# A change to a kernel

A Trainium2 kernel in Tile for eight cores. Each change is traced through the code before it is run; then its result is given, and at the end why.

## The inputs

From the reference program:

~~~python
kernel_name = 'mk_conv_seq_d2_conv_nchw512_8b27bb'
~~~

The reference program's inputs, by name, type and shape, before any split over the cores:

~~~text
x: bfloat16 [1, 512, 64, 64]
L0_conv_gn_w: bfloat16 [512]
L0_conv_gn_b: bfloat16 [512]
L0_conv_wq: bfloat16 [512, 512]
L0_conv_bq: bfloat16 [512]
L0_conv_wk: bfloat16 [512, 512]
L0_conv_bk: bfloat16 [512]
L0_conv_wv: bfloat16 [512, 512]
L0_conv_bv: bfloat16 [512]
L0_conv_wo: bfloat16 [512, 512]
L0_conv_bo: bfloat16 [512]
L1_conv_w_qkv: bfloat16 [1536, 512]
L1_conv_w_dw: bfloat16 [1536, 1, 5, 5]
L1_conv_w_pw: bfloat16 [192, 8, 8]
L1_conv_w_proj: bfloat16 [512, 1024]
L1_conv_bn_gamma: bfloat16 [512]
L1_conv_bn_beta: bfloat16 [512]
~~~

## The kernel

This version passes the check below. Parts that the changes do not touch are left out, as marked.

~~~python
import math
import ml_dtypes
import numpy as np
import concourse.bass as bass
from concourse import mybir
AX = ("core_a", "core_b", "hbm")
F32 = mybir.dt.float32
BF = mybir.dt.bfloat16
I32 = mybir.dt.int32
ACTF = mybir.ActivationFunctionType
OP = mybir.AluOpType
AXL = mybir.AxisListType
ENG = mybir.EngineType
RS2 = 1.0 / math.sqrt(2.0)
NCH = 8
PITCH = 66
FL = 808
FLS = (808, 932)
NORM_LIMIT = 339.0
NVH = 8
NWARM = 16
NXA = 5
# ... lines 23 to 37 left out
def _const_table():
    p = np.arange(128)
    ident = np.eye(128)
    m1 = ((p[:, None] % 64) // 16 == (p[None, :] % 64) // 16) / 32.0
    m2 = (p[:, None] % 64 == p[None, :] % 64) / 2.0
    mask8 = (p[:, None] % 64) // 8 == np.arange(64)[None, :] // 8
    maskh = (p[:, None] // 8) % 4 == np.arange(4)[None, :]
    nmask = p[:, None] // 32 == np.arange(32)[None, :] % 4
    m8 = p[:, None] // 8 == p[None, :] // 8
    i64 = p[:, None] % 64 == np.arange(64)[None, :]
    rb = 0.5 * ((p[:, None] % 32) // 2 == np.arange(128)[None, :] // 8)
    return np.concatenate([ident, m1, m2, mask8, maskh, nmask, m8, i64, rb], axis=1).astype(ml_dtypes.bfloat16)
def kernel(tc, ins, outs):
# ... lines 51 to 57 left out
    CW = ctab_np.shape[1]
    main = tc.sbuf_pool(name="main", bufs=1)
    with main as mp:
        def T(shape, dt, name):
            return mp.tile(shape, dt, name=name)
# ... lines 63 to 68 left out
        QT = T([128, 4096], BF, "QT")
        KT = T([128, 4096], BF, "KT")
# ... lines 71 to 75 left out
        X4 = [T([128, 6, FLS[i]], BF, f"X4{i}") for i in range(2)]
        x1l = T([128, 4, 512], BF, "x1l")
        ufs = T([128, 4, 1], F32, "ufs")
        pj = T([128, 2, 4, 256], BF, "pj")
        BD = T([128, 128], BF, "BD")
        DEN = T([128, 32], BF, "DEN")
        eps15 = T([128, 1], F32, "eps15")
        QALL = T([128, 4096], BF, "QALL")
        wqkvT = T([128, 4, 192], BF, "wqkvT")
        Fm = T([128, 4, 192], BF, "Fm")
        WoT = T([128, 4, 4, 128], BF, "WoT")
        wprojT = T([128, 8, 512], BF, "wprojT")
        WC = T([128, 6, 9, 32], BF, "WC")
        xb = T([128, 4, 512], BF, "xb")
        call = T([128, 4, 5], F32, "call")
        vm64 = T([64, 1], F32, "vm64")
# ... lines 92 to 103 left out
        stata = T([128, 8, 4, 2], F32, "stata")
        identb = cst[:, 0:128]
        M1 = cstf[:, 0:128]
        M2 = cstf[:, 128:256]
# ... lines 108 to 112 left out
        RBC = cst[:, 676:804]
# ... lines 114 to 116 left out
        def Gp(h, s):
            g, k = (s // 2, s % 2) if h == 0 else (2, s)
            return Gh[g][:, 2048 * k:2048 * k + 2048].rearrange("p (r c) -> p r c", r=8)
        with tc.collective(
            replica_groups=groups, sems=17,
            shared_outs=[call[:], vma[:], attn_all[:], KT[:], x_all[:], stata[:], V_sb[:], QKraw[:]],
        ) as cc:
            sem_st, sem_ag, sem_a2a, sem_bn, sem_g, sem_vm = (
                cc.sems[0], cc.sems[1:9], (cc.sems[9], cc.sems[16]), cc.sems[10], cc.sems[11:15], cc.sems[15])
            with tc.sbuf_pool(name="head", bufs=1) as hp, \
                    tc.psum_pool(name="hps", bufs=2) as pp:
                def F(n, name):
                    return hp.tile([128, n], F32, name=name)
                xs = hp.tile([128, 2048], BF, name="xs")
                gw = hp.tile([128, 2], BF, name="gw")
# ... lines 132 to 136 left out
                wqk_sb = hp.tile([128, 512], BF, name="wqk_sb")
                wv_sb = hp.tile([64, 512], BF, name="wv_sb")
                bqk = hp.tile([128, 1], BF, name="bqk")
                bvc = hp.tile([64, 1], BF, name="bvc")
# ... lines 141 to 150 left out
                def load_x(c):
                    nc.gpsimd.dma_start(out=x_all[:, :, 512 * c:512 * c + 512], in_=xv[:, :, 512 * c:512 * c + 512])
                with tc.manual_schedule(engines={ENG.PE, ENG.Activation, ENG.DVE, ENG.Pool}):
# ... lines 154 to 158 left out
                    R = F(11, "R")
                    wt = F(4, "wt")
                    st = hp.tile([128, 4, 6], F32, name="st")
# ... lines 162 to 182 left out
                    def colsel(t, s):
                        return t.rearrange("o (q s) -> o s q", s=4)[:, s]
                    wqkT = hp.tile([128, 4, 128], BF, name="wqkT")
                    wvT = hp.tile([128, 4, 64], BF, name="wvT")
                    psg = pp.tile([128, 12], F32, name="psg", tag="sm")
                    nc.tensor.matmul(psg[:, 0:11], M1, R[:], start=True, stop=True)
                    nc.tensor.matmul(psg[:, 11:12], M2, R[:, 0:1], start=True, stop=True)
                    pst = pp.tile([128, 4, 128], BF, name="pst", tag="tr", bufs=1)
                    for s in range(4):
                        nc.tensor.transpose(pst[:, s, :], colsel(wqk_sb[:], s), identb)
                    pst2 = pp.tile([128, 4, 64], BF, name="pst2", tag="qk", bufs=5)
                    for s in range(4):
                        nc.tensor.transpose(pst2[:, s, :], colsel(wv_sb[:], s), identb[0:64, 0:64])
                    warm = pp.tile([128, 512], F32, name="warm", tag="qk", bufs=5)
# ... lines 197 to 201 left out
                    nmg, var1, rs1 = F(1, "nmg"), F(1, "var1"), F(1, "rs1")
                    def STT(out, a, sc, b, o0=OP.mult, o1=OP.add):
                        nc.vector.scalar_tensor_tensor(out=out, in0=a, scalar=sc, in1=b, op0=o0, op1=o1)
                    def rstd(out, var):
                        nc.vector.tensor_scalar_max(var, var, 0.0)
                        nc.scalar.activation(out, var, ACTF.Ln, bias=epst[:])
                        nc.scalar.activation(out, out, ACTF.Exp, scale=-0.5)
# ... lines 209 to 250 left out
                    bcf = hp.tile([128, 4, 5], BF, name="bcf")
                    wqkTs = hp.tile([128, 4, 128], BF, name="wqkTs")
# ... lines 253 to 263 left out
                    sq = hp.tile([128, 4096], BF, name="sq")
                    psf = pp.tile([1, 1], F32, name="psf", tag="tr", bufs=1)
                    flag = hp.tile([1, 1], I32, name="flag")
                    b2bc = hp.tile([128, 4, 128], BF, name="b2bc")
                    pqs = {}
                    def qk_mm(c):
                        for k in range(2):
                            pqs[c + k] = pp.tile([128, 512], F32, name="psqk", tag="qk", bufs=5)
                        for s in range(4):
                            for k in range(2):
                                nc.tensor.matmul(pqs[c + k][:], wqkTs[:, s, :], x_all[:, s, 512 * (c + k):512 * (c + k) + 512],
                                                 start=s == 0, stop=s == 3)
                    def qk_evac(c):
                        cs = slice(512 * c, 512 * c + 512)
                        nc.scalar.activation(QT[:, cs], pqs[c][:], ACTF.Identity, bias=qkb[:])
                        if c in (1, 3, 5, 7):
                            nc.scalar.activation(sq[:, cs], pqs[c][:], ACTF.Square, bias=qkb[:])
                        else:
                            nc.vector.tensor_tensor(out=sq[:, cs], in0=QT[:, cs], in1=QT[:, cs], op=OP.mult)
                        for b in range(2):
                            nc.vector.tensor_copy(KT[64 * b:64 * b + 32, cs], QT[64 * b + 32:64 * b + 64, cs])
                    def check(half):
                        pn = pp.tile([128, 512], F32, name="pn", tag="sm")
                        for j in range(4):
                            c = 4 * half + j
                            nc.tensor.matmul(pn[32 * j:32 * j + 32, :], nmask, sq[:, 512 * c:512 * c + 512],
                                             start=True, stop=True, tile_position=(0, 32 * j))
                        nc.vector.reduce_max(nm[:, half:half + 1], pn[:], AXL.X)
                        nc.vector.tensor_single_scalar(viol[:, half:half + 1], nm[:, half:half + 1], NORM_LIMIT, OP.is_gt)
                    def vgroup_mm(ps, mt0, n):
                        for m in range(n):
                            mt = mt0 + m
                            for s in range(4):
                                nc.tensor.matmul(ps[:, m, :], x_all[:, s, 128 * mt:128 * mt + 128], wvTs[:, s, :],
                                                 start=s == 0, stop=s == 3)
                    def vgroup_add(ps, mt0, n):
                        nc.vector.tensor_tensor(
                            out=V_sb[:, mt0:mt0 + n, :, 0:32], in0=ps[:, 0:n].rearrange("p m (b d) -> p m b d", b=2),
                            in1=bvb[:].rearrange("p (b d) -> p b d", b=2).unsqueeze(1).to_broadcast([128, n, 2, 32]), op=OP.add)
                    def vgroup(ps, mt0, n):
                        vgroup_mm(ps, mt0, n)
                        vgroup_add(ps, mt0, n)
                    psb = pp.tile([128, 5], F32, name="psb", tag="sm")
# ... lines 307 to 323 left out
                    psm = pp.tile([64, 5], F32, name="psm", tag="sm")
                    for s in range(4):
                        nc.tensor.matmul(psm[:], wvT[:, s, :], bcf[:, s, :], start=s == 0, stop=s == 3)
                    psv = pp.tile([128, 64], F32, name="psv", tag="sm")
# ... lines 328 to 332 left out
                    vps = [pp.tile([128, 4, 64], F32, name="psvv", tag="qk", bufs=5) for g in range(NVH // 4)]
# ... lines 334 to 337 left out
                    vml = hp.tile([64, 2], F32, name="vml")
# ... lines 339 to 350 left out
                with tc.If(rv > 0):
                    identf = F(128, "identf")
                    nc.vector.tensor_copy(identf[:], identb)
                    mx = hp.tile([128, 2, 32], F32, name="mx")
                    with tc.For_i(0, 32, 1) as t:
                        qs = hp.tile([128, 128], BF, name="qs")
                        nc.vector.tensor_copy(qs[:], QT[:, bass.ds(t * 128, 128)])
                        for b in range(2):
                            hs = slice(64 * b, 64 * b + 64)
                            mq = hp.tile([128, 8], F32, name="mq", bufs=2)
                            for j in range(8):
                                pn = pp.tile([128, 512], F32, name="pn", tag="qk", bufs=5)
# ... lines 363 to 366 left out
                    psx = pp.tile([64, 128], F32, name="psx", tag="sm")
                    nc.tensor.transpose(psx[:], mx[:].rearrange("p b t -> p (b t)"), identf[:])
                    mxr = hp.tile([64, 128], BF, name="mxr")
# ... lines 370 to 375 left out
            PS = tc.psum_pool(name="psS", bufs=2), tc.psum_pool(name="psA", bufs=1), tc.psum_pool(name="psL", bufs=2)
            with PS[0] as pS, PS[1] as pA, PS[2] as pL:
              with tc.sbuf_pool(name="prep", bufs=1) as wp, tc.sbuf_pool(name="attn", bufs=1) as ap:
                wq1 = wp.tile([128, 512], BF, name="wq1")
                wv1 = wp.tile([64, 512], BF, name="wv1")
# ... lines 381 to 384 left out
                pwl = wp.tile([64, 3, 8], BF, name="pwl")
                dwl = wp.tile([64, 3, 25], BF, name="dwl")
# ... lines 387 to 391 left out
                wo_sb = wp.tile([128, 4, 512], BF, name="wo_sb")
# ... lines 393 to 396 left out
                def L(shape, dt, name):
                    return pL.tile(shape, dt, name=name, tag="L")
                def prep_items():
                    items = []
                    def tr_wqkv(half):
                        def f():
                            src, w = (wq1, 128) if half == 0 else (wv1, 64)
                            ps = L([128, 4, w], BF, "pwt")
                            for s in range(4):
                                nc.tensor.transpose(ps[:, s, :], colsel(src[:], s), identb[0:w, 0:w])
                            o = slice(0, 128) if half == 0 else slice(128, 192)
                            nc.vector.tensor_copy(wqkvT[:, :, o], ps[:])
                        return f
                    def fold(sc):
                        def f():
                            ps = L([128, 192], F32, "pfold")
                            for so in range(4):
                                nc.tensor.matmul(ps[:], colsel(wo_sb[:, so, :], sc), wqkvT[:, so, :],
                                                 start=so == 0, stop=so == 3)
                            nc.vector.tensor_copy(Fm[:, sc, :], ps[:])
                        return f
                    ub = wp.tile([128, 4, 2], BF, name="ub")
                    uf = wp.tile([128, 4, 1], F32, name="uf")
                    vmb = wp.tile([128, 4, 2], BF, name="vmb")
                    def hilo(dst, src):
                        nc.vector.tensor_copy(dst[:, :, 0:1], src)
                        nc.vector.tensor_tensor(out=dst[:, :, 1:2], in0=src, in1=dst[:, :, 0:1], op=OP.subtract)
                    def ubias():
                        ps = L([128, 4, 2], F32, "pub")
                        for so in range(4):
                            for sc in range(4):
                                nc.tensor.matmul(ps[:, so, :], WoT[:, sc, so, :], vmb[:, sc, :], start=sc == 0, stop=sc == 3)
                        nc.vector.tensor_tensor(out=uf[:], in0=ps[:, :, 0:1], in1=bo_p[:].unsqueeze(2), op=OP.add)
                        nc.vector.tensor_tensor(out=uf[:], in0=ps[:, :, 1:2], in1=uf[:], op=OP.add)
                        hilo(ub, uf[:])
                        nc.vector.tensor_scalar_mul(ufs[:], uf[:], RS2)
# ... lines 433 to 445 left out
                    PWd = wp.tile([64, 3, 4, 4, 8], BF, name="PWd")
                    DW = wp.tile([128, 6, 9], F32, name="DW")
                    dwp = wp.tile([64, 3, 6, 6], F32, name="dwp")
# ... lines 449 to 459 left out
                    def convw0():
                        for t in range(3):
                            nc.vector.tensor_tensor(
                                out=PWd[:, t], in0=pwl[:, t, :].unsqueeze(1).unsqueeze(1).to_broadcast([64, 4, 4, 8]),
                                in1=maskh[0:64, :].unsqueeze(1).unsqueeze(3).to_broadcast([64, 4, 4, 8]), op=OP.mult)
                    def convw(hh):
                        def f():
                            ps = L([128, 3, 32], F32, "pcw")
                            for t in range(3):
                                nc.tensor.matmul(ps[:, t, :], PWd[32 * hh:32 * hh + 32, t].rearrange("p a b c -> p (a b c)"),
                                                 identb[32 * hh:32 * hh + 32, 32 * hh:32 * hh + 32],
                                                 start=True, stop=True, tile_position=(32 * hh, 0))
                            for t in range(3):
                                nc.vector.tensor_tensor(
                                    out=WC[:, 2 * t + hh], in0=ps[:, t, :].unsqueeze(1).to_broadcast([128, 9, 32]),
                                    in1=DW[:, 2 * t + hh, :].unsqueeze(2).to_broadcast([128, 9, 32]), op=OP.mult)
                        return f
                    def tr_wo(sc):
                        def f():
                            ps = L([128, 4, 128], BF, "pwo")
                            for so in range(4):
                                nc.tensor.transpose(ps[:, so, :], colsel(wo_sb[:, so, :], sc), identb)
                            nc.vector.tensor_copy(WoT[:, sc], ps[:])
                        return f
                    wpt = {}
                    def ld_wp(so):
                        def f():
                            wpt[so] = wp.tile([128, 1024], BF, name="wp_sb", bufs=2)
                            wv_ = ins["L1_conv_w_proj"][:, :].rearrange("(q s) (a r c) -> s a q r c", s=4, a=2, r=8)
                            for a_ in range(2):
                                nc.sync.dma_start(out=wpt[so][:].rearrange("q (r a c) -> a q r c", r=8, a=2)[a_], in_=wv_[so, a_])
                        return f
                    def tr_wp(so, half):
                        def f():
                            ps = L([128, 4, 128], BF, "pwp")
                            src = wpt[so][:].rearrange("o (r c) -> o r c", r=8)
                            for k in range(4):
                                nc.tensor.transpose(ps[:, k, :], src[:, 4 * half + k], identb)
                            nc.vector.tensor_copy(wprojT[:, 4 * half:4 * half + 4, 128 * so:128 * so + 128], ps[:])
                        return f
# ... lines 500 to 503 left out
                    def wp_item(so, half):
                        def f():
                            if half == 0:
                                tr_wp(so, 0)()
                            else:
                                tr_wp(so, 1)()
                                if so < 2:
                                    ld_wp(so + 2)()
                        return f
# ... lines 513 to 516 left out
                def raw_x_last():
                    nonlocal ps_r
                    ps_r = pS.tile([128, 2, 512], F32, name="ps_s")
                    raw_qk(NCH - 1, 0, 4)
                    raw_v(NCH - 1, 0)
                def x1_mm(ps, s):
                    nc.tensor.matmul(ps, identb, xb[:, s, :], start=True, stop=False)
                    for sc in range(4):
                        nc.tensor.matmul(ps, WoT[:, sc, s, :],
                                         attn_all[:, bass.ds(pid, 1), sc, :].rearrange("p o n -> p (o n)"),
                                         start=False, stop=sc == 3)
                def x1_send(s):
                    incs_x.append(cc.remote_dma_broadcast_einops(X1g[:, s], x1l[:, s, :], remote_sem=sem_g[0], repeat="R p c -> S p R c"))
                def x1_pair():
                    psx = pS.tile([128, 2, 512], F32, name="ps_s")
                    for s in range(2):
                        x1_mm(psx[:, s, :], s)
                    for s in range(2):
                        nc.scalar.activation(x1l[:, s, :], psx[:, s, :], ACTF.Identity, bias=ufs[:, s, :], scale=RS2)
                    for s in range(2):
                        x1_send(s)
                ps_r = None
                incs_x = []
                def raw_qk(c, k0, k1):
                    cs = slice(512 * c, 512 * c + 512)
                    if k0 == 0:
                        st_["qk"] = L([128, 512], F32, "pqk") if c < NCH - 1 else ps_r[:, 0, :]
                    for k in range(k0, k1):
                        s = k % 4
                        if k < 4:
                            nc.tensor.matmul(st_["qk"][:], wqkvT[:, s, 0:128], x_all[:, s, cs], start=s == 0, stop=False)
                        else:
                            nc.tensor.matmul(st_["qk"][:], Fm[:, s, 0:128], attn_all[:, c, s, :], start=False, stop=s == 3)
                    if k1 == 8:
                        nc.vector.tensor_scalar(QKraw[:, 8 * c:8 * c + 8, 0:64],
                                                st_["qk"][:].rearrange("p (y w) -> p y w", w=64), RS2, qkvb[:, 0:1], OP.mult, OP.add)
                        nc.vector.tensor_relu(QKr[:, cs].rearrange("p (y w) -> p y w", w=64), QKraw[:, 8 * c:8 * c + 8, 0:64])
                def raw_v(c, part):
                    if part == 0:
                        st_["v"] = L([128, 256], F32, "pv") if c < NCH - 1 else ps_r[:, 1, 0:256]
                    ps = st_["v"]
                    for s in range(4):
                        for h in range(2):
                            if part == 0:
                                rhs, w = x_all[:, s, 512 * c + 256 * h:512 * c + 256 * h + 256], wqkvT
                            else:
                                rhs, w = attn_all[:, c, s, 256 * h:256 * h + 256], Fm
                            nc.tensor.matmul(ps[64 * h:64 * h + 64, :], w[:, s, 128:192], rhs,
                                             start=(part == 0 and s == 0), stop=(part == 1 and s == 3),
                                             tile_position=(0, 64 * h), skip_group_check=True)
                    if part == 1:
                        nc.vector.tensor_scalar(Vraw[:, c, :, 0:64], ps[:].rearrange("p (y w) -> p y w", w=64), RS2, qkvb[:, 1:2], OP.mult, OP.add)
                        nc.vector.tensor_copy(Vc[c % 2][:].rearrange("p (y w) -> p y w", w=64), Vraw[:, c, :, 0:64])
                def slot_off(sy, sx):
                    return 2 + 4 * PITCH - sy * PITCH - sx
                def carry(b):
                    if b:
                        nc.vector.tensor_copy(X4[b % 2][:, :, 0:4 * PITCH], X4[(b - 1) % 2][:, :, 8 * PITCH:12 * PITCH])
# ... lines 575 to 606 left out
                def raw_tr(c):
                    ps = L([128, 6, 128], BF, "ptr")
                    for j in range(4):
                        nc.tensor.transpose(ps[:, j, :], QKr[:, 512 * c + 128 * j:512 * c + 128 * j + 128], identb)
                    for j in range(2):
                        nc.tensor.transpose(ps[:, 4 + j, :], Vc[c % 2][:, 128 * j:128 * j + 128], identb)
                    nc.vector.tensor_copy(kTt[0][c % 2][:], ps[:, 0:4, 64:128])
                    nc.vector.tensor_copy(
                        vTt[0][c % 2][:, :, 0:64].rearrange("p (h j) d -> p h j d", h=2),
                        ps[:, 4:6, :].rearrange("p j (h d) -> p h j d", h=2))
                def blk_rows(b):
                    return max(0, 8 * b - 2), min(64, 8 * b + 6)
                def x4win(b, g, y, off, nr):
                    b = min(b, 7)
                    st0 = (y - 8 * b + 2) * PITCH + off
                    return X4[b % 2][:, g, st0:st0 + nr * PITCH].rearrange("p (r w) -> p r w", w=PITCH)[:, :, 0:64]
                def conv_a(b, p0, p1):
                    r0, r1 = blk_rows(b)
                    nr = r1 - r0
                    if p0 == 0:
                        st_["ca"] = L([128, 512], F32, "pca")
                    ps = st_["ca"]
                    for pos in range(p0, p1):
                        i, j = pos // 3, pos % 3
                        for t, g in enumerate((2, 3, 0, 1)):
                            nc.tensor.matmul(ps[32 * t:32 * t + 32, 0:64 * nr], WC[:, g, pos, :],
                                             x4win(b, g, r0, 2 * i * PITCH + 2 * j, nr),
                                             start=pos == 0, stop=pos == 8, tile_position=(0, 32 * t), skip_group_check=True)
                    if p1 == 9:
                        nc.vector.tensor_relu(QALL[:, 64 * r0:64 * r1], ps[:, 0:64 * nr])
                def conv_b(b, p0, p1):
                    r0, r1 = blk_rows(b)
                    if p0 == 0:
                        st_["cb"] = L([128, 256], F32, "pcb")
                    ps = st_["cb"]
                    for pos in range(p0, p1):
                        i, j = pos // 3, pos % 3
                        for h in range(2):
                            ra = r0 + 4 * h
                            nr = min(4, r1 - ra)
                            if nr <= 0:
                                continue
                            for g in range(2):
                                t = 2 * h + g
                                nc.tensor.matmul(ps[32 * t:32 * t + 32, 0:64 * nr], WC[:, 4 + g, pos, :],
                                                 x4win(b, 4 + g, ra, 2 * i * PITCH + 2 * j, nr),
                                                 start=pos == 0, stop=pos == 8, tile_position=(0, 32 * t), skip_group_check=True)
                    if p1 == 9:
                        for h in range(2):
                            nr = min(4, r1 - r0 - 4 * h)
                            if r1 - r0 == 8:
                                if h == 0:
                                    nc.vector.tensor_copy(vagg[b % 2][:], ps[:])
                            elif nr > 0:
                                nc.vector.tensor_copy(vagg[b % 2][64 * h:64 * h + 64, 0:64 * nr], ps[64 * h:64 * h + 64, 0:64 * nr])
                def agg_tr(b):
                    r0, r1 = blk_rows(b)
                    nt = (r1 - r0) // 2
                    ps = L([128, 6, 128], BF, "pta")
                    for j in range(nt):
                        nc.tensor.transpose(ps[:, j, :], QALL[:, 64 * r0 + 128 * j:64 * r0 + 128 * j + 128], identb)
                    kT, vT = kTt[1][b % 2], vTt[1][b % 2]
                    for j in range(2):
                        rows = 128 if nt > 2 + j else (64 if nt > j else 0)
                        if rows:
                            nc.tensor.transpose(ps[:, 4 + j, 0:rows], vagg[b % 2][0:rows, 128 * j:128 * j + 128], identb[0:rows, 0:rows])
                    nc.vector.tensor_copy(kT[:, 0:nt, :], ps[:, 0:nt, 0:64])
                    if nt == 4:
                        nc.vector.tensor_copy(vT[:, :, 0:64].rearrange("p (h j) d -> p h j d", h=2),
                                              ps[:, 4:6, :].rearrange("p j (h d) -> p h j d", h=2))
                    else:
                        n0 = min(2, nt)
                        nc.vector.tensor_copy(vT[:, 0:n0, 0:64], ps[:, 4:4 + n0, 0:64])
                        if nt > 2:
                            nc.vector.tensor_copy(vT[:, 2, 0:64], ps[:, 4, 64:128])
                    nc.gpsimd.tensor_copy(QALL[0:64, 64 * r0:64 * r1], QKr[0:64, 64 * r0:64 * r1])
                def vk(c, b):
                    ps = L([128, 65], F32, "pvk")
                    if c is not None:
                        for j in range(4):
                            nc.tensor.matmul(ps[0:64, :], kTt[0][c % 2][:, j, :], vTt[0][c % 2][:, j, :],
                                             start=j == 0, stop=j == 3, tile_position=(0, 0), skip_group_check=True)
                    r0, r1 = blk_rows(b)
                    nt = (r1 - r0) // 2
                    for j in range(nt):
                        nc.tensor.matmul(ps[64:128, :], kTt[1][b % 2][:, j, :], vTt[1][b % 2][:, j, :],
                                         start=j == 0, stop=j == nt - 1, tile_position=(0, 64), skip_group_check=True)
                    sl = slice(0, 128) if c is not None else slice(64, 128)
                    nc.vector.tensor_tensor(out=vkacc[sl, :], in0=vkacc[sl, :], in1=ps[sl, :], op=OP.add)
                SC = 1.0 / math.sqrt(32.0)
                NB = NCH * 32
                accs = {}
                Es = {}
                def scores(b):
                    c, mt = b // 32, b % 32
                    ps = pS.tile([128, 2, 512], F32, name="ps_s")
                    for h in range(2):
                        for u in range(2):
                            nc.tensor.matmul(ps[64 * u:64 * u + 64, h, :],
                                             KT[64 * h:64 * h + 64, 128 * mt + 64 * u:128 * mt + 64 * u + 64],
                                             QT[64 * h:64 * h + 64, 512 * c:512 * c + 512],
                                             start=True, stop=True, tile_position=(64 * h, 64 * u), skip_group_check=True)
                    e = ap.tile([128, 2, 512], BF, name="e", bufs=5)
                    nc.scalar.activation(e[:], ps[:], ACTF.Exp, scale=SC)
                    Es[b] = e
                def pv(b):
                    c, mt = b // 32, b % 32
                    if mt == 0:
                        accs[c] = [pA.tile([128, 512], F32, name=f"acc{i}") for i in range(2)]
                    e = Es.pop(b)
                    for u in range(2):
                        for h in range(2):
                            nc.tensor.matmul(accs[c][u][64 * h:64 * h + 64, :], V_sb[64 * u:64 * u + 64, mt, h, :],
                                             e[64 * u:64 * u + 64, h, :], start=mt == 0, stop=mt == 31,
                                             tile_position=(64 * u, 64 * h), skip_group_check=True)
                def normalise(c, between=None):
                    t0 = ap.tile([128, 512], F32, name="nt0")
                    dn = ap.tile([64, 512], F32, name="ndn")
# ... lines 725 to 727 left out
                    for n in parts:
                        if last:
                            nc.scalar.activation(t0[:, n], accs[c][0][:, n], ACTF.Copy)
                        else:
                            nc.vector.tensor_copy(t0[:, n], accs[c][0][:, n])
                    for n in parts:
                        nc.vector.tensor_tensor(out=t0[:, n], in0=t0[:, n], in1=accs[c][1][:, n], op=OP.add)
                        for h in range(2):
                            sl = slice(32 * h, 32 * h + 32)
                            src = t0[64 * h + 32:64 * h + 64, n]
                            if last:
                                nc.scalar.activation(dn[sl, n], src, ACTF.Ln)
                            else:
                                nc.vector.tensor_copy(dn[sl, n], src)
                        if last:
                            nc.scalar.activation(dn[:, n], dn[:, n], ACTF.Exp, scale=-1.0)
                        else:
                            nc.vector.reciprocal(dn[:, n], dn[:, n])
                    if between:
                        between[0]()
                    for k, n in enumerate(parts):
                        for h in range(2):
                            sl = slice(32 * h, 32 * h + 32)
                            nc.vector.tensor_tensor(out=al[sl, n], in0=t0[64 * h:64 * h + 32, n], in1=dn[sl, n], op=OP.mult)
                        if between and k == 0:
                            between[1]()
# ... lines 754 to 756 left out
                    cc.wait_inc(sem_ag[c], inc, acquire=[attn_all[:, c]])
                nc.gpsimd.tensor_copy(cstf[:, 256:384], cst[:, 484:612])
                sched = {}
                pre, pre2 = prep_items()
                nc.gpsimd.memset(vkacc[:], 0.0)
                nc.gpsimd.memset(BD[:], 0.0)
                nc.gpsimd.memset(DEN[:], 0.0)
                nc.gpsimd.memset(eps15[:], 1e-15)
                for i in range(2):
                    for j in range(2):
                        nc.gpsimd.memset(vTt[i][j][:], 1.0)
                nc.gpsimd.memset(QKraw[:, :, 64:66], 0.0)
                nc.gpsimd.memset(Vraw[:, :, :, 64:66], 0.0)
                for i in range(2):
                    nc.gpsimd.memset(X4[i][:], 0.0)
                for k, f in pre:
                    sched.setdefault(k, []).append(f)
# ... lines 774 to 794 left out
                with tc.manual_schedule(engines={ENG.PE, ENG.Activation, ENG.DVE}):
                    for b in range(NB + 2):
# ... lines 797 to 799 left out
                        if b < 32 or b >= NB:
                            todo = [b - 2] if b >= 2 else []
                        elif o in (2, 3):
                            todo = []
# ... lines 804 to 813 left out
                        if o == 1 and b > 32:
                            normalise(b // 32 - 1)
                        for f in sched.get(b, []) if o == 1 else []:
                            f()
                    c = NCH - 1
                    left = [f for k in sorted(sched) if k >= NB for f in sched[k]]
                    def part1():
                        raw_x_last()
                        mark = L([1, 2], F32, "mark")
                        nc.tensor.matmul(mark[:], identb[:, 0:1], identb[:, 0:2], start=True, stop=True)
                        nc.vector.tensor_copy(at_loc[c % 2][0:1, 0:2], mark[:])
                        left[0]()
                    def part2():
                        left[1]()
                        left[2]()
                    normalise(c, (part1, part2))
                    left[3]()
                    warm = pS.tile([128, 2, 512], F32, name="ps_s")
                    for k in range(NWARM2):
                        nc.tensor.matmul(warm[:, 0, :], identb, QT[:, 0:512], start=True, stop=True)
                    for f in left[4:]:
                        f()
# ... lines 836 to 845 left out
                    conv_a(8, 0, 9)
                    conv_b(8, 0, 9)
                    vk(c, c)
                    agg_tr(8)
                    vk(None, 8)
              with tc.sbuf_pool(name="tail", bufs=1) as tp, \
                      tc.manual_schedule(engines={ENG.PE, ENG.Activation, ENG.DVE, ENG.Pool}):
                ksr = tp.tile([128, 1], F32, name="ksr")
                c8 = tp.tile([128, 64], F32, name="c8")
                vkc = tp.tile([128, 64], F32, name="vkc")
                nck = tp.tile([128, 1], F32, name="nck")
                cep = tp.tile([128, 1], F32, name="cep")
                st6 = tp.tile([128, 4, 2, 6], F32, name="st6")
                mv4 = tp.tile([128, 4, 2], F32, name="mv4")
                pns, prs = {}, {}
                de = tp.tile([128, 2, 512], F32, name="de")
                rec = tp.tile([128, 2, 512], BF, name="rec")
                pd = pS.tile([128, 2, 512], F32, name="ps_s")
                incs, incg, psp = [], {}, []
                def qrhs(g, k):
                    c0 = 4 * (g % 2) + 2 * k
                    return QALL[:].rearrange("p (a h n) -> p h a n", h=2, n=256)[:, g // 2, c0:c0 + 2, :]
                def den_mm(h):
                    for j in range(4):
                        nc.tensor.matmul(pd[32 * j:32 * j + 32, h, :], DEN[:], qrhs(2 * h + j // 2, j % 2),
                                         start=True, stop=True, tile_position=(0, 32 * j))
                def recip(h):
                    nc.scalar.activation(de[:, h, :], pd[:, h, :], ACTF.Ln, bias=eps15[:])
                    nc.scalar.activation(rec[:, h, :], de[:, h, :], ACTF.Exp, scale=-1.0)
                def num_mm(h, j):
                    pns[h, j] = pA.tile([128, 512], F32, name=f"acc{j % 2}")
                    nc.tensor.matmul(pns[h, j][:], BD[:], qrhs(2 * h + j // 2, j % 2), start=True, stop=True)
                def rec_mm(h, j):
                    prs[h, j] = L([128, 512], F32, "prs")
                    nc.tensor.matmul(prs[h, j][:], RBC[32 * j:32 * j + 32, :], rec[32 * j:32 * j + 32, h, :],
                                     start=True, stop=True, tile_position=(32 * j, 0))
                def quot(h, j):
                    a_h = QT[:, 2048 * h:2048 * h + 2048]
                    nsb = tp.tile([128, 512], F32, name="nsb", bufs=2)
                    nc.scalar.activation(nsb[:], pns[h, j][:], ACTF.Identity, bias=cep[:])
                    nc.vector.tensor_tensor(out=a_h[:, 512 * j:512 * j + 512], in0=nsb[:], in1=prs[h, j][:], op=OP.mult)
                    if j == 3:
                        AR_h = KT[:, 2048 * h:2048 * h + 2048].rearrange("p (s c) -> p s c", s=8)
                        incs.append(cc.remote_dma_broadcast_einops(
                            AR_h, a_h.rearrange("p (s c) -> p s c", s=8), remote_sem=sem_a2a[h], rearrange="R p S c -> S p R c"))
                def proj(h):
                    cc.wait_inc(sem_a2a[h], incs[h], acquire=[KT[:, 2048 * h:2048 * h + 2048]])
                    AR_h = KT[:, 2048 * h:2048 * h + 2048].rearrange("p (s c) -> p s c", s=8)
                    for s in range(4):
                        o = psp[s][:, 256 * h:256 * h + 256]
                        for r in range(8):
                            nc.tensor.matmul(o, wprojT[:, r, 128 * s:128 * s + 128], AR_h[:, r, :], start=r == 0, stop=r == 7)
                        nc.vector.bn_stats(out=st6[:, s, h, :], in_=o)
                        if h:
                            nc.vector.bn_aggr(out=mv4[:, s, :], in_=st6[:, s].rearrange("p a b -> p (a b)"))
                        nc.scalar.activation(pj[:, h, s, :], o, ACTF.Copy)
                def gather(h, s0, s1, sem):
                    inc = 0
                    for s in range(s0, s1):
                        inc += cc.remote_dma_broadcast_einops(Gp(h, s), pj[:, h, s, :], remote_sem=sem, repeat="R p c -> S p R c")
                    return inc
                def x1_late_mm(s):
                    psx[s] = pS.tile([128, 2, 512], F32, name="ps_s")
                    x1_mm(psx[s][:, 0, :], s)
                def x1_late(s):
                    nc.scalar.activation(x1l[:, s, :], psx[s][:, 0, :], ACTF.Identity, bias=ufs[:, s, :], scale=RS2)
                    x1_send(s)
                psx = {}
                for h in range(2):
                    sl = slice(64 * h, 64 * h + 64)
                    nc.vector.tensor_scalar_mul(DEN[sl, 16 * h:16 * h + 16], mask8[sl, 0:64:4], vkacc[sl, 64:65])
                psc = L([128, 65], F32, "psc")
                nc.tensor.matmul(psc[:], M8, vkacc[:], start=True, stop=True)
                den_mm(0)
                den_mm(1)
                recip(0)
                x1_late_mm(2)
                nc.vector.tensor_scalar_add(ksr[:], psc[:, 64:65], 1e-20)
                nc.vector.reciprocal(ksr[:], ksr[:])
                nc.vector.tensor_scalar_mul(nck[:], vkacc[:, 64:65], -1.0)
                nc.vector.tensor_scalar_mul(c8[:], psc[:, 0:64], ksr[:])
                nc.vector.scalar_tensor_tensor(out=vkc[:], in0=c8[:], scalar=nck[:], in1=vkacc[:, 0:64], op0=OP.mult, op1=OP.add)
                for h in range(2):
                    sl = slice(64 * h, 64 * h + 64)
                    nc.vector.tensor_tensor(out=BD[sl, sl], in0=vkc[sl, :], in1=mask8[sl, :], op=OP.mult)
                nc.vector.tensor_tensor(out=c8[:], in0=c8[:], in1=I64, op=OP.mult)
                nc.vector.reduce_sum(cep[:], c8[:], AXL.X)
                nc.vector.tensor_scalar_mul(cep[:], cep[:], -1e-15)
                num_mm(0, 0)
                rec_mm(0, 0)
                x1_late(2)
                recip(1)
                num_mm(0, 1)
                rec_mm(0, 1)
                quot(0, 0)
                num_mm(0, 2)
                rec_mm(0, 2)
                quot(0, 1)
                num_mm(0, 3)
                rec_mm(0, 3)
                quot(0, 2)
                x1_late_mm(3)
                num_mm(1, 0)
                rec_mm(1, 0)
                quot(0, 3)
                x1_late(3)
                num_mm(1, 1)
                rec_mm(1, 1)
                quot(1, 0)
# ... lines 955 to 960 left out
                psp += [pS.tile([128, 2, 512], F32, name="ps_s")[:, 0, :] for _ in range(2)]
                psp += [L([128, 512], F32, "psp"), L([128, 512], F32, "psp")]
                quot(1, 3)
                proj(0)
                incg[0] = gather(0, 0, 4, sem_g[1])
                proj(1)
                nc.vector.tensor_scalar_mul(statl[:, :, 0:1], mv4[:, :, 0:1], 0.125)
                sqm = tp.tile([128, 4, 1], F32, name="sqm")
                nc.vector.tensor_tensor(out=sqm[:], in0=mv4[:, :, 0:1], in1=statl[:, :, 0:1], op=OP.mult)
                STT(statl[:, :, 1:2], mv4[:, :, 1:2], 0.125, sqm[:])
                inc = cc.remote_dma_broadcast_einops(stata[:], statl[:], remote_sem=sem_bn, repeat="R p s f -> S p R s f")
                incg[1] = gather(1, 0, 2, sem_g[2])
                incg[2] = gather(1, 2, 4, sem_g[3])
                cc.wait_inc(sem_bn, inc, acquire=[stata[:]])
                tot = tp.tile([128, 8], F32, name="tot")
                nc.vector.tensor_reduce(tot[:], stata[:].rearrange("p r s f -> p (s f) r"), AXL.X, OP.add)
                totv = tot[:].rearrange("p (s f) -> p s f", f=2)
                var = tp.tile([128, 4, 1], F32, name="bvar")
                nc.vector.tensor_tensor(out=var[:], in0=totv[:, :, 0:1], in1=totv[:, :, 0:1], op=OP.mult)
                nc.vector.tensor_tensor(out=var[:], in0=totv[:, :, 1:2], in1=var[:], op=OP.subtract)
                nc.vector.tensor_scalar_max(var[:], var[:], 0.0)
                eps5 = tp.tile([128, 1], F32, name="eps5")
                nc.vector.memset(eps5[:], 1e-5)
                scl = tp.tile([128, 4, 1], F32, name="scl")
                shf = tp.tile([128, 4, 1], F32, name="shf")
                nc.scalar.activation(scl[:], var[:], ACTF.Ln, bias=eps5[:])
                nc.scalar.activation(scl[:], scl[:], ACTF.Exp, scale=-0.5)
                nc.vector.tensor_tensor(out=scl[:], in0=scl[:], in1=bng[:].unsqueeze(2), op=OP.mult)
                nc.vector.tensor_tensor(out=shf[:], in0=totv[:, :, 0:1], in1=scl[:], op=OP.mult)
                nc.vector.tensor_tensor(out=shf[:], in0=bnb[:].unsqueeze(2), in1=shf[:], op=OP.subtract)
                outv = out2d.rearrange("(q s) (r h c) -> s h q r c", s=4, r=8, h=2)
                cc.wait_inc(sem_g[0], sum(incs_x), acquire=[x_all[:]])
                def wait_g(h, s):
                    if h == 0 and s == 0:
                        cc.wait_inc(sem_g[1], incg[0], acquire=[Gh[0], Gh[1]])
                    elif h == 1 and s % 2 == 0:
                        cc.wait_inc(sem_g[2 + s // 2], incg[1 + s // 2], acquire=[Gh[2][:, 2048 * s:2048 * s + 4096]])
                def scale_act(h, s):
                    gv = Gp(h, s)
                    nc.scalar.activation(gv, gv, ACTF.Identity, bias=shf[:, s, :], scale=scl[:, s, :])
                def scale_dve(h, s, r0, r1):
                    gv = Gp(h, s)[:, r0:r1, :]
                    nc.vector.tensor_scalar(gv, gv, scl[:, s, :], shf[:, s, :], OP.mult, OP.add)
                def fin(h, s, r0, r1):
                    gv = Gp(h, s)[:, r0:r1, :]
                    nc.vector.tensor_tensor(out=gv, in0=gv, in1=X1g[:, s, r0:r1, 256 * h:256 * h + 256], op=OP.add)
                    nc.sync.dma_start(out=outv[s, h][:, r0:r1, :], in_=gv)
                wait_g(0, 0)
# ... lines 1009 to 1028 left out
~~~

## The check

Each version is built for the chip and then run in the instruction-level simulator with its race detector on. The run must end, and the outputs must be finite and agree with the reference within bounds. A version can fail by a data race, a semaphore race, a deadlock, NaN or inf, wrong values, a read of memory that it has not written, or a refusal by the build. The simulator fills memory that was never written with NaN and refuses most reads of bytes that still belong to an earlier tile. Tile gives a tile its slot at its first write; tiles of one tag take their slots in the order in which the code first writes them, while other ready work may be reordered; a deadlock over slots is found when the kernel is built.

## Change 1, to the kernel above

~~~diff
--- before.py
+++ after.py
@@ -519,14 +519,20 @@
                     ps_r = pS.tile([128, 2, 512], F32, name="ps_s")
                     raw_qk(NCH - 1, 0, 4)
                     raw_v(NCH - 1, 0)
-                def x1_mm(ps, s):
-                    nc.tensor.matmul(ps, identb, xb[:, s, :], start=True, stop=False)
-                    for sc in range(4):
+                def x1_mm(ps, s, k0=0, k1=5):
+                    if k0 == 0:
+                        nc.tensor.matmul(ps, identb, xb[:, s, :], start=True, stop=False)
+                    for sc in range(max(k0 - 1, 0), k1 - 1):
                         nc.tensor.matmul(ps, WoT[:, sc, s, :],
                                          attn_all[:, bass.ds(pid, 1), sc, :].rearrange("p o n -> p (o n)"),
                                          start=False, stop=sc == 3)
                 def x1_send(s):
                     incs_x.append(cc.remote_dma_broadcast_einops(X1g[:, s], x1l[:, s, :], remote_sem=sem_g[0], repeat="R p c -> S p R c"))
+                def x1_late_mm(s, k0=0, k1=5):
+                    if k0 == 0:
+                        psx[s] = pS.tile([128, 2, 512], F32, name="ps_s")
+                    x1_mm(psx[s][:, 0, :], s, k0, k1)
+                psx = {}
                 def x1_pair():
                     psx = pS.tile([128, 2, 512], F32, name="ps_s")
                     for s in range(2):
@@ -846,8 +852,11 @@
                     conv_a(8, 0, 9)
                     conv_b(8, 0, 9)
                     vk(c, c)
+                    x1_late_mm(2, 0, 1)
                     agg_tr(8)
+                    x1_late_mm(2, 1, 3)
                     vk(None, 8)
+                    x1_late_mm(2, 3, 5)
               with tc.sbuf_pool(name="tail", bufs=1) as tp, \
                       tc.manual_schedule(engines={ENG.PE, ENG.Activation, ENG.DVE, ENG.Pool}):
                 ksr = tp.tile([128, 1], F32, name="ksr")
@@ -881,9 +890,8 @@
                                      start=True, stop=True, tile_position=(32 * j, 0))
                 def quot(h, j):
                     a_h = QT[:, 2048 * h:2048 * h + 2048]
-                    nsb = tp.tile([128, 512], F32, name="nsb", bufs=2)
-                    nc.scalar.activation(nsb[:], pns[h, j][:], ACTF.Identity, bias=cep[:])
-                    nc.vector.tensor_tensor(out=a_h[:, 512 * j:512 * j + 512], in0=nsb[:], in1=prs[h, j][:], op=OP.mult)
+                    nc.vector.scalar_tensor_tensor(out=a_h[:, 512 * j:512 * j + 512], in0=pns[h, j][:], scalar=cep[:],
+                                                   in1=prs[h, j][:], op0=OP.add, op1=OP.mult)
                     if j == 3:
                         AR_h = KT[:, 2048 * h:2048 * h + 2048].rearrange("p (s c) -> p s c", s=8)
                         incs.append(cc.remote_dma_broadcast_einops(
@@ -904,13 +912,9 @@
                     for s in range(s0, s1):
                         inc += cc.remote_dma_broadcast_einops(Gp(h, s), pj[:, h, s, :], remote_sem=sem, repeat="R p c -> S p R c")
                     return inc
-                def x1_late_mm(s):
-                    psx[s] = pS.tile([128, 2, 512], F32, name="ps_s")
-                    x1_mm(psx[s][:, 0, :], s)
                 def x1_late(s):
                     nc.scalar.activation(x1l[:, s, :], psx[s][:, 0, :], ACTF.Identity, bias=ufs[:, s, :], scale=RS2)
                     x1_send(s)
-                psx = {}
                 for h in range(2):
                     sl = slice(64 * h, 64 * h + 64)
                     nc.vector.tensor_scalar_mul(DEN[sl, 16 * h:16 * h + 16], mask8[sl, 0:64:4], vkacc[sl, 64:65])
@@ -918,8 +922,9 @@
                 nc.tensor.matmul(psc[:], M8, vkacc[:], start=True, stop=True)
                 den_mm(0)
                 den_mm(1)
+                x1_late(2)
                 recip(0)
-                x1_late_mm(2)
+                x1_late_mm(3)
                 nc.vector.tensor_scalar_add(ksr[:], psc[:, 64:65], 1e-20)
                 nc.vector.reciprocal(ksr[:], ksr[:])
                 nc.vector.tensor_scalar_mul(nck[:], vkacc[:, 64:65], -1.0)
@@ -933,7 +938,7 @@
                 nc.vector.tensor_scalar_mul(cep[:], cep[:], -1e-15)
                 num_mm(0, 0)
                 rec_mm(0, 0)
-                x1_late(2)
+                x1_late(3)
                 recip(1)
                 num_mm(0, 1)
                 rec_mm(0, 1)
@@ -944,11 +949,9 @@
                 num_mm(0, 3)
                 rec_mm(0, 3)
                 quot(0, 2)
-                x1_late_mm(3)
                 num_mm(1, 0)
                 rec_mm(1, 0)
                 quot(0, 3)
-                x1_late(3)
                 num_mm(1, 1)
                 rec_mm(1, 1)
                 quot(1, 0)
~~~

### Trace

1. The hunks in order.
 - `x1_mm` gains `k0`, `k1`. It splits five matmuls: one of `identb` by `xb[:, s, :]`, then four of `WoT[:, sc, s, :]`.
 - `x1_late_mm` and `psx = {}` move from the tail block into the attention block. Pool `pS`, tag `ps_s`, bufs 2, a tile of two 2 KiB banks.
 - After `vk(c, c)`, column block 2 is computed in pieces (0,1), (1,3), (3,5), between `agg_tr(8)` and `vk(None, 8)`.
 - `quot` loses the SBUF tile `nsb` and its ScalarE pass. One VectorE `scalar_tensor_tensor` takes `in0=pns[h, j]`, `scalar=cep`, `in1=prs[h, j]` and writes `QT`.
 - In the tail, `x1_late(2)` goes ahead of `recip(0)`, `x1_late_mm(3)` takes the old place of block 2's matmuls, and `x1_late(3)` takes the old place of `x1_late(2)`.

2. Do the split ranges cover every term once? (0,1): k0 is 0, so the identity matmul runs with `start=True`. The range is max(-1,0) to 0, so no further term. (1,3): the range is 0 to 2, so sc 0 and 1. (3,5): the range is 2 to 4, so sc 2 and 3, and `stop=sc == 3` falls on the last. The default (0,5) gives identity and sc 0 to 3. No term is missing or doubled.

3. Does a start flag between the pieces clear the open group? `agg_tr(8)` writes `L([128, 6, 128], BF, "pta")`, and `vk` writes `L([128, 65], F32, "pvk")`. Both come from `pL`, while the open group lies in a `pS` tile. The Trainium skill, on PSUM, states that `first_mm` clears only the 2 KiB bank it writes, within the written quadrants. Two live tiles do not share a bank, so the partial sum of block 2 survives. `psx[2][:, 0, :]` is 512 fp32, exactly one bank.

4. Do the names resolve? `x1_pair` assigns its own local `psx`. The kernel-level `psx` was earlier a PSUM tile of the norm branch and is rebound to `{}` before the first `x1_late_mm` call. `x1_late` reads that dict later, and nothing printed rebinds it after that.

5. Are the operands of block 2 written by then? `WoT`, `xb` and `ufs` are the buffers that `x1_pair` uses for blocks 0 and 1. `attn_all` at `pid` is acquired chunk by chunk through `cc.wait_inc(sem_ag[c], inc, acquire=[attn_all[:, c]])`. The last chunk is consumed by raw work on chunk 7 before `vk(c, c)` in program order. The call places for the wait and for `x1_pair` are partly left out. Tile orders the reads after writes to these named tiles.

6. Can the two `ps_s` slots deadlock? First writes come in the order `psx[2]`, `pd` (at `den_mm(0)`), `psx[3]`, then two `psp` tiles. `psx[2]` takes one slot and `pd` the other once earlier tiles are read. `psx[3]` needs the slot of `psx[2]`, whose last reader is `x1_late(2)`. That stands before `x1_late_mm(3)` in the code and waits on matmuls that were issued earlier.
 ScalarE runs `x1_late(2)`, `recip(0)`, `x1_late(3)`, `recip(1)`. `x1_late(3)` waits for `x1_late_mm(3)`, which on TensorE precedes `num_mm(0, 0)` and waits for nothing later. The two `psp` tiles need the ends of `recip(1)` and `x1_late(3)`, both issued before them. No cycle.

7. Do the sends still balance? `x1_late(2)` and `x1_late(3)` each call `x1_send` once, so `sum(incs_x)` keeps its two late terms. The single wait on `sem_g[0]` follows both calls. `x1l[:, 2]` and `x1l[:, 3]` have one writer each, followed by the broadcast.

8. The accumulators with `nsb` gone: `num_mm(0, 2)` reuses `acc0`, whose reader is now the VectorE instruction of `quot(0, 0)`, issued before it. `acc1` is freed likewise by `quot(0, 1)` before `num_mm(0, 3)`. For tag `L`, `psc` is read by the `ksr` and `c8` operations before `rec_mm(0, 1)` needs its slot. `cep` is scaled by -1e-15 on VectorE ahead of `quot(0, 0)`, and Tile supplies the wait. The scalar is fp32 [128, 1], which is legal.

9. Is the arithmetic of the fused instruction the same? `op0=OP.add` gives num + cep, and `op1=OP.mult` multiplies by the reciprocal broadcast. Algebraically this matches the removed pair.

10. Where do both tensor inputs lie? `pns[h, j] = pA.tile([128, 512], F32, ...)`, and `pA` is `tc.psum_pool(name="psA", bufs=1)`. `prs[h, j] = L([128, 512], F32, "prs")`, and `L` allocates from `pL`, also a `psum_pool`. So `in0` and `in1` are both PSUM tensors, for h = 0, 1 and j = 0 to 3. The removed ScalarE pass had copied the first one to SBUF.
 The Trainium skill's page on PSUM states that a VectorE instruction may take at most one tensor input from PSUM, and that trn2 given two reads the second as zeros and reports no error. Its exceptions are pointer scalars and two match pairs, and this instruction is neither: `cep` is the pointer scalar and does not count, but `prs` is a tensor.

11. Following that: with `prs` read as zeros, each element of `QT` becomes (num + cep) × 0 = 0. The first trip writes columns 0 to 511 and the last of half 1 writes 3584 to 4095, so all 4096 columns are zero. The broadcasts carry zeros to `KT`, `proj` gives zero, and `bn_stats` gives mean 0 and variance 0.
 The `eps5` bias of 1e-5 keeps the Ln finite, so `scl` is finite and `shf` equals `bnb`. The output is then X1 plus the batch-norm bias, with the whole convolution branch missing. It is finite and wrong beyond any sensible bound.

12. Could the other reordering produce NaN first? `recip` still adds `eps15` before Ln, and `de` and `rec` are written before use. Nothing there changes.

13. Weighing: the matmul split, the slots, the names and the send counts all close. The double PSUM input in `quot` is certain on every schedule, in all eight calls. The Trainium skill describes it as silent zeros rather than an error, so wrong finite values are the likeliest first failure. A refusal of the operand pair at build is the nearest alternative.

Verdict before the run: it gives wrong values (chance of passing: 12 in 100).

### Result

The version was refused by the build.

~~~text
AssertionError: scalar_tensor_tensor: in0 and in1 cannot both be in PSUM; an instruction reads at most one non-scalar input from PSUM (copy one to SBUF first)
~~~

## Trying a fix

Step 10 already found this fault: `in0=pns[h, j][:]` comes from `pA` and `in1=prs[h, j][:]` from `pL`, both PSUM pools, and the build refuses the pair that the message names `in0` and `in1`. The repair must put one of them in SBUF; copying `prs` on VectorE keeps the fused instruction and leaves ScalarE out of `quot`.

~~~diff
--- before.py
+++ after.py
@@ -891,6 +891,8 @@
                 def quot(h, j):
                     a_h = QT[:, 2048 * h:2048 * h + 2048]
+                    rsb = tp.tile([128, 512], F32, name="rsb", bufs=2)
+                    nc.vector.tensor_copy(rsb[:], prs[h, j][:])
                     nc.vector.scalar_tensor_tensor(out=a_h[:, 512 * j:512 * j + 512], in0=pns[h, j][:], scalar=cep[:],
-                                                   in1=prs[h, j][:], op0=OP.add, op1=OP.mult)
+                                                   in1=rsb[:], op0=OP.add, op1=OP.mult)
                     if j == 3:
                         AR_h = KT[:, 2048 * h:2048 * h + 2048].rearrange("p (s c) -> p s c", s=8)
~~~

Each `quot` now reads one PSUM tensor per VectorE instruction, and the fp32 copy loses nothing. `rsb` takes exactly the SBUF that `nsb` held: two slots of 2 KiB per partition. Its slots and those of `acc0`, `acc1` and `L` are freed by VectorE work earlier in the code. What remains is a fault that the refusal hid, in the moved block 2 matmuls or the earlier sends; steps 2, 3, 6 and 7 speak against one. Chance of passing: 88 in 100.

The patched version passed the check.

The run confirms the cure for the check: one tensor input of the fused instruction is now in SBUF. The patched version was not run on a chip. The patch keeps the fusion but gives up its copy-free form, adding a VectorE pass to every `quot` call; copying `pns` would also do. Six of the eight calls are printed, so for `quot(1, 1)` and `quot(1, 2)` the order of the slots rests on left-out lines. The forecast has `acc0` freed by "VectorE work"; under `if last`, ScalarE is among its readers in `normalise`.

## Why change 1 failed

The rule that decides is an operand limit: a VectorE instruction takes at most one non-scalar input from PSUM. The Trainium skill's page on PSUM gives it, and the builder enforces it when the instruction is made. Before the change ScalarE put the numerator and its bias in the SBUF tile `nsb`, so the product read only one input from PSUM.

On a chip. The build refuses this version, so no program exists and nothing reaches a chip.

The trace in hindsight. Step 10 found the right instruction, the right two pools and the right rule. Step 11 is where the forecast went astray: it follows the operand pair into execution and computes a zero `QT`, assuming that the instruction would be emitted. The skill's sentence about zeros and no reported error describes the chip given such an instruction; here the builder refuses to make one.

The check as stated counts "a refusal by the build" as a failure, and a build comes before any simulation. Both pools are fixed in the code as PSUM, so the breach is visible from the operands alone. Step 13 named refusal only as "the nearest alternative" and ranked it below wrong values, although an operand rule broken in this static way is met first.

Step 1 misplaces two pieces of block 2: only (1,3) stands between `agg_tr(8)` and `vk(None, 8)`, while (0,1) stands before `agg_tr(8)` and (3,5) after `vk(None, 8)`. The result does not turn on this. The zero result of step 11 was never run. Steps 2, 3, 6 and 7, on the matmul split, the slots and the sends, agree with the pass of the patched version, which keeps those parts of the change.

To carry over. When a change gives a VectorE instruction two tensor inputs, for instance by fusing a ScalarE evacuation into it, check the pool of each input: two from PSUM break the one-input limit, for which a pointer scalar does not count. Forecast a build refusal for such a pair rather than reasoning on to the values it would compute.
